# A change to a kernel

A Trainium2 kernel in raw Bass. Each change is traced through the code before it is run; then its result is given, and at the end why.

## The inputs

The reference program's inputs, by name, type and shape:

~~~text
x: float32 [3125, 256]
src: int32 [50000]
dst: int32 [50000]
edge_attr_16: float32 [50000, 16]
edge_type_3: int32 [50000]
node_type_6: int32 [3125]
L0_gnn_Wk: float32 [6, 256, 256]
L0_gnn_bk: float32 [6, 256]
L0_gnn_Wq: float32 [6, 256, 256]
L0_gnn_bq: float32 [6, 256]
L0_gnn_Wv: float32 [6, 256, 256]
L0_gnn_bv: float32 [6, 256]
L0_gnn_relation_pri: float32 [3, 8]
L0_gnn_Wa: float32 [3, 32, 32]
L0_gnn_Wm: float32 [3, 32, 32]
L0_gnn_ln_g: float32 [256]
L0_gnn_ln_b: float32 [256]
L0_mix_Wqkv: float32 [768, 256]
L0_mix_ln1_g: float32 [256]
L0_mix_ln1_b: float32 [256]
L0_mix_W1: float32 [256, 256]
L0_mix_b1: float32 [256]
L0_mix_W2: float32 [256, 256]
L0_mix_b2: float32 [256]
L0_mix_ln2_g: float32 [256]
L0_mix_ln2_b: float32 [256]
L0_ffn_attention_mask: float32 [8, 1, 1, 128]
L0_ffn_wr: float32 [256, 1]
L0_ffn_br: float32 [1]
L0_ffn_w1: float32 [256, 1024]
L0_ffn_b1: float32 [1024]
L0_ffn_w2: float32 [1024, 256]
L0_ffn_b2: float32 [256]
~~~

## The kernel

This version passes the check below. Parts that the changes do not touch are left out, as marked.

~~~python
from contextlib import ExitStack
import numpy as np
import concourse.bass as bass
import concourse.mybir as mybir
F32 = mybir.dt.float32
I32 = mybir.dt.int32
BF16 = mybir.dt.bfloat16
ALU = mybir.AluOpType
ACT = mybir.ActivationFunctionType
AX = mybir.AxisListType.X
ds = bass.ds
P = 128
N, D = 3125, 256
C = D // P
H, DK = 8, 32
NTY, ETY = 6, 3
TH = ETY * H
NT = -(-N // P)
NP = NT * P
LAST = N - (NT - 1) * P
NS = (N + NTY * (P - 1)) // P
E = 50000
EG = 4
BT = 2 * EG
NB = -(-E // (P * BT))
# ... lines 26 to 33 stand in the diff
KW = WN * ETY
NPASS = -(-N // (2 * WN))
ERAW = -(-ET // P)
UN, CG = 6, 3
MIX_PARTS = [(t, min(2, NT - t)) for t in range(0, NT, 2)]
HP = P // 2
SEARCH_AT = 6
SEARCH_STEPS = 4 + NT + 4
SELECT_STEPS = 1 + C + 1 + 4
NU = -(-NG // UN)
NCK = -(-NG // CG)
RW = 2 * WN
CR = CG * RW
HALF_AT = 5
H_OF = (2 * (HALF_AT + 1) * UN, NHG - 2 * (HALF_AT + 1) * UN)
H_AT = (0, H_OF[0])
HW = max(H_OF)
EARLY = 5
EARLY_AT = HALF_AT + 3
STATS_AT = (13, 14, 15)
T_AT = 1
W_AT = T_AT + NHG
W_HALF = W_AT + H_OF[0] * WN
AR = W_AT + NHG * WN
GR, XR = 8, 6
F = 4 * D
FJ = F // P
KSEL = max(1, int(0.5 * N)) - 1
EPS_LN, EPS_ATTN = 1e-5, 1e-6
BIG = -3.0e38
EMPTY = -1.0e30
BITS, ROUNDS = 4, 8
GT, NQ, COUNT_AT = 2, 2, 28
TURNS = 7, 8
FS = FJ // NQ
NPER = -(-NT // GT)
def build(nc, a, out):
    def scratch(name, shape, dt=F32):
        return nc.dram_tensor(name, shape, dt, kind="Internal").ap()
    kv_d = scratch("kv_scratch", (NP + NS * P, 2 * D))
    q_d = scratch("q_scratch", (NP + NS * P, ETY * D))
    xn_d = scratch("xn_scratch", (NP, D))
    mix_d = scratch("mix_scratch", (NP, D))
    agg_d = scratch("agg_scratch", (AR, D))
    v_d = scratch("edge_v_scratch", (NB, P, BT * D))
    key_d = scratch("key_scratch", (ET, P), BF16)
    x_d = a["x"]
    q_rows = q_d.rearrange("n (t d) -> (n t) d", d=D)
    with ExitStack() as ctx:
        def sb(name, shape, dt=F32):
            return ctx.enter_context(nc.sbuf_tensor(name, shape, dt))
        class Arena:
            def __init__(self, name, size):
                self.t, self.size, self.at = sb(name, [P, size]), size, 0
            def reset(self, at=0):
                self.at = at
            def take(self, *shape):
                n = int(np.prod(shape))
                v = self.t[:, self.at:self.at + n]
                self.at += n
                assert self.at <= self.size, self.at
                if len(shape) == 2:
                    return v.rearrange("p (a b) -> p a b", b=shape[1])
                if len(shape) == 3:
                    return v.rearrange("p (a b c) -> p a b c", b=shape[1], c=shape[2])
                if len(shape) == 4:
                    return v.rearrange("p (a b c d) -> p a b c d", b=shape[1], c=shape[2], d=shape[3])
                return v
# ... lines 102 to 104 left out
        wmix = sb("wmix", [P, 4 * C * D])
        wqT, w1T, w2T = (wmix[:, i * C * D:(i + 1) * C * D].rearrange("p (c o) -> p c o", c=C) for i in range(3))
# ... lines 107 to 137 left out
        big = Arena("big", NG * C * 2 * KW + RING_BIG * EG * 2 * D)
        edge = Arena("edge", 7808)
# ... lines 140 to 172 left out
        tiles_f = big.take(NTY)
        start_f = big.take(NTY + 1)
        pos_f = big.take(NT)
        tile_i, lane_i = big.take(NT).bitcast(I32), big.take(NT).bitcast(I32)
        tile_f, lane_f = big.take(NT), big.take(NT)
        pad_f, slot_f, empty_f = (big.take(NS) for _ in range(3))
        stats = big.take(NT, 6)
        mv_all = big.take(NT, 2)
        var_all = big.take(NT)
        rstd_all = big.take(NT)
        slot_ty = big.take(NS)
        slot_tyi = big.take(NS).bitcast(I32)
        from_i = big.take(NS).bitcast(I32)
        to_i = big.take(NS).bitcast(I32)
        xs_at = big.at
        xs = big.take(2, D)
        xT_s = big.take(2, D)
        kmin = big.take(2, D)
        kexp = big.take(2, D)
        kf = big.take(2, D)
        state = edge.take(C, D + 1)
        stateT = edge.take(C, C * P)
        nmr_all = edge.take(NT)
        xg = edge.take(2, D)
        xgT = edge.take(2, D)
        wq = edge.take(2, C * D)
        qT = edge.take(2, C * P)
        mix_end = big.at
        big.reset(mix_at)
        qmin = big.take(2, D)
        qexp = big.take(2, D)
        qf = big.take(2, D)
        tx = big.take(2, D)
        xh = big.take(2, D)
        x1T = big.take(3, D)
        hT = big.take(2, D)
        assert big.at <= rel_end
        big.reset(xs_at)
        x2m = big.take(2, D)
        mo = big.take(2, D)
        den = big.take(2, H)
        sts, mvs, rss = big.take(4, 6), big.take(4, 2), big.take(4, 2)
        nmr = big.take(2)
        x1g = big.take(3, D)
        assert big.at <= mix_end
        tab_at = edge.at
        lane_of = edge.take(NT, P // 2).rearrange("p a b -> p (a b)").bitcast(BF16).rearrange("p (t m) -> p t m", m=P)
        slot_of_node = edge.take(NT, NS).rearrange("p a b -> p (a b)").bitcast(BF16).rearrange("p (t m) -> p t m", m=2 * NS)
        in_tile = edge.take(NT, NS)
        edge.reset(tab_at)
        tab_kv = edge.take(2, 2 * D)
        tab_q = edge.take(2, ETY * D)
        xr = edge.take(2, D)
        edge.reset()
        big.reset()
# ... lines 228 to 234 stand in the diff
        oneh = edge.take(RING, 2, P)
        qwin = edge.take(QRING, D)
        s3 = edge.take(2, (BT + 1) * TH)
# ... lines 238 to 243 stand in the diff
        edge.reset()
        big.reset()
        fb_s = big.take(ET, H)
        fb_s3 = big.take(ET, TH)
        fb_qi = big.take(ET).bitcast(I32)
        fb_idx = big.take(BT).bitcast(I32)
        fb_idq = big.take(BT).bitcast(I32)
        big.reset(kv_at + 2 * EG * 2 * D)
        fb_q = big.take(BT, D)
        fb_f = big.take(ET)
        fb_in = big.take(ET)
        big.reset(kv_at + 4 * EG * 2 * D)
        fb_w = big.take(ET, H)
        fb_acc = big.take(C, KW + 1)
        fb_iota = big.take(KW + 1)
        fb_off = big.take(1)
        fb_m = big.take(TH)
        fb_mT = big.take(1)
        big.reset(kv_at)
        fb_v = big.take(BT, D)
        fb_oh = big.take(BT, KW + 1)
        rows_c = edge.take(NT, D)
        selT = edge.take(C, ETY, P)
        sel96 = edge.take(TH)
        mneg = edge.take(1)
        fexp = edge.take(NB)
        fz = edge.take(NB)
        ftot = edge.take(2)
        fac = edge.take(NB)
        base_p = edge.take(2, 2)
        slot_p, in_p, tail_f = (edge.take(2) for _ in range(3))
        node_f, last_f, cnt_f, is_head, no_row = (edge.take(NT) for _ in range(5))
        last_i, cnt_i = (edge.take(NT).bitcast(I32) for _ in range(2))
        junk = edge.take(NHG)
        edge.reset()
        big.reset(kv_at)
        fw1 = big.take(C, F)
        fw2 = big.take(FJ, D)
# ... lines 282 to 288 stand in the diff
        base_f = vecs["L0_mix_b2"][:, 0:NHG + 1]
        heads, tails, total = wqT, w1T, w2T
        big.reset()
        cols_c = big.take(C, NP)
        ga, xn = big.take(GR, D), big.take(GR, D)
        gb = big.take(3, D)
        x3 = big.take(XR, D)
        xo2 = big.take(D)
        sm3, mv3, rs3 = big.take(3, 6), big.take(3, 2), big.take(3, 2)
        sm4, mv4, rs4 = big.take(3, 6), big.take(3, 2), big.take(3, 2)
        fh = big.take(2, FJ, GT * P)
        tri3 = big.take(P)
        limit, room = big.take(1), big.take(1)
        digits_i, cand_i, bits_i = (big.take(15).bitcast(I32) for _ in range(3))
        flip_i, top_i, digit_i, theta_i = (big.take(1).bitcast(I32) for _ in range(4))
        reach = big.take(15, NT)
        counts, enough = big.take(15), big.take(15)
        marks = big.take(2, NT)
        ahead = big.take(NT)
        run = [big.take(NT) for _ in range(2)]
        assert big.at <= kv_at
        psum = ctx.enter_context(nc.psum_tensor("ps", [P, 8 * 512], F32))
        ps = [psum[:, i * 512:(i + 1) * 512] for i in range(8)]
        hslot = [psum[:, i * 1024:(i + 1) * 1024] for i in range(2)]
        stage_sems, stage_no, settled = [], [0], [None]
        def sem(name):
            stage_sems.append(nc.alloc_semaphore(name=f"s{stage_no[0]}_{name}"))
            return stage_sems[-1]
        def pair(name):
            return [sem(f"{name}0"), sem(f"{name}1")]
        def new_stage():
            if stage_sems:
                nc.clear_and_free_semaphores(stage_sems)
                nc.all_engine_barrier()
            stage_sems.clear()
            stage_no[0] += 1
            settled[0] = sem("settled")
        def settle(eng):
            eng.sem_inc(settled[0], 1)
        class Tile:
            def __init__(self, i, k, n):
                self.i, self.k, self.n, self.t = i, k, n, 2 * i + k
            def at(self, d):
                j = self.k + d
                v = Tile(self.i + j // 2, j % 2, self.n)
                return None if isinstance(v.t, int) and not 0 <= v.t < self.n else v
        def flat(n, body, more=0):
            for t in range(n + more):
                body(Tile(t // 2, t % 2, n))
        def seen(eng, event, tile, unit=1):
            if tile is not None and isinstance(event, list):
                eng.wait_ge(event[tile.k], unit * (tile.i + 1))
            elif tile is not None:
                eng.wait_ge(event, tile.t + 1)
        def seen_all(eng, event, n, unit=1):
            seen(eng, event, Tile((n - 1) // 2, (n - 1) % 2, n), unit)
# ... lines 345 to 360 left out
        def at_least(eng, event, count):
            if count > 0:
                eng.wait_ge(event, count)
# ... lines 364 to 412 left out
        with nc.Block() as block:
            @block.sync
            def _(sp):
# ... lines 416 to 454 left out
                for g in range(P // DK):
                    sp.dma_start(bd_a[g * DK:(g + 1) * DK, 0, :, g % 2 * DK:(g % 2 + 1) * DK],
                                 a["gnn_WaT"].rearrange("t k d -> k t d")).then_inc(s_bd, 16)
                    sp.dma_start(bd_m[g * DK:(g + 1) * DK, :, g * DK:(g + 1) * DK],
# ... lines 459 to 499 left out
            def _(pool):
# ... lines 501 to 525 left out
                for v, pat in ((hmask[:, 0:P].rearrange("p (g m) -> p g m", m=DK), [[-DK, 4], [0, DK]]),
                               (hmask[:, P:P + 4], [[-DK, 4]])):
                    c(pool.affine_select(out=v, in_=v, compare_op=ALU.is_ge, fill=0.0, base=0, pattern=pat,
                                         channel_multiplier=1))
                    c(pool.affine_select(out=v, in_=v, compare_op=ALU.is_ge, fill=0.0, base=DK - 1,
# ... lines 531 to 608 left out
            def _(act):
# ... lines 610 to 627 left out
                for t in range(NT):
                    front(t + 1)
                    act.wait_ge(k_ps, t + 1)
                    at_least(act, exp_done, t - 1)
                    act.activation(kmin[:, t % 2, :], ps[2 + t % 2][:, 0:D], ACT.Relu, scale=-1.0).then_inc(min_done, 1)
                    at_least(act, kf_done, t - 1)
# ... lines 634 to 721 left out
            def _(pe):
# ... lines 723 to 729 left out
                def front(t):
# ... lines 731 to 733 left out
                    at_least(pe, cols_done, t - 1)
# ... lines 735 to 746 left out
                def turn_edges(j, turn):
                    pe.wait_ge(s_rawf, 1)
                    at_least(pe, s_edge, turn)
# ... lines 750 to 755 left out
                for t in range(NT):
# ... lines 757 to 759 left out
                    at_least(pe, kf_done, t - 1)
# ... lines 761 to 918 left out
            def _(dve):
# ... lines 920 to 1027 left out
                def scaled_blocks():
                    dve.wait_ge(s_bias, 16 * N_BIAS)
                    dve.wait_ge(s_bd, 16 * (P // DK) * 2)
# ... lines 1031 to 1033 left out
                    c(dve.tensor_scalar(pri[:, :], pri[:, :], float(1.0 / np.sqrt(DK).astype(np.float32)), None, ALU.mult))
                    for ch in (1, 0):
                        for hf in range(2):
                            r = slice(hf * HP, (hf + 1) * HP)
                            h = 4 * ch + 2 * hf
                            c(dve.tensor_tensor(bd_a[r, ch, :, :].rearrange("p t (h d) -> p t h d", d=DK),
                                                bd_a[r, 0, :, :].rearrange("p t (h d) -> p t h d", d=DK),
                                                pri[r, :].rearrange("p (t h d) -> p t h d", t=ETY, d=1)
                                                [:, :, h:h + 2, :].to_broadcast([HP, ETY, 2, DK]), ALU.mult))
# ... lines 1043 to 1046 left out
                for t in range(NT):
                    at_least(dve, acc_done, t - 1)
# ... lines 1049 to 1145 left out
                def attend(t):
# ... lines 1147 to 1154 left out
                    cm(dve.tensor_tensor(tx[:, t.k, :].rearrange("p (c h d) -> p c h d", c=C, d=DK),
                                         t3d[:, :, 0:P].rearrange("p c (h d) -> p c h d", d=DK),
                                         den[:, t.k, :].rearrange("p (c h d) -> p c h d", c=C, d=1).to_broadcast([P, C, 4, DK]),
# ... lines 1158 to 1194 left out
            got = [sem(f"rows_in{k}") for k in range(RING)]
            qin = [sem(f"q_window_in{k}") for k in range(QRING)]
            kin = [sem(f"key_rows_in{k}") for k in range(KRING)]
            ab, oh, oc, qd, pr, sc, ms, yd, ye, ud, ue = (sem(n) for n in (
# ... lines 1199 to 1213 left out
            mB_ps = ps[1][:, P:P + TH]
            z_ps = ps[1][0:4 * TH, 160:160 + NB]
            sum_ps = ps[2][:, 0:2 * P]
            own_ps = {NG - 3: ps[4][:, 0:2 * P], NG - 2: ps[5][:, 0:2 * P], NG - 1: ps[6][:, 0:2 * P]}
            own_rows = {NG - 3: dist, NG - 2: ohT[:, 1, :], NG - 1: ohT[:, 0, :]}
            def sums_of(g):
                return own_ps[g] if g in own_ps else sum_ps
            def rows_of_sums(g):
                return own_rows[g] if g in own_rows else ysum
            scr = ps[3][:, 0:2 * BT * H].rearrange("p (u k) -> p u k", u=2)
            wgt = ps[3][:, 2 * BT * H:4 * BT * H].rearrange("p (u k) -> p u k", u=2)
            qr_ps = [psum[:, (4 + 2 * u) * 512:(6 + 2 * u) * 512] for u in range(2)]
            fac_ps = [ps[7][:, 0:ETY * NB], ps[0][:, 0:ETY * NB]]
            def in_range(g):
                return 0 <= g < NG
            def passes_of(eng):
                return eng.value_load(npass_i[0:1, 0:1], min_val=1, max_val=NPASS)
            @block.sync
            def _(sp):
                def q_window(g):
                    s, u = g % QRING, g // QRING
                    at_least(sp, qd, g - QRING + 1)
                    for hg in range(2):
                        at = sp.value_load(base_q[0:1, 2 * g + hg:2 * g + hg + 1], min_val=0, max_val=ETY * (NP - KW // ETY - 1))
                        sp.dma_start(qwin[64 * hg:64 * hg + 64, s, :], q_rows[ds(at, 64), :]).then_inc(qin[s], 16)
                def keys(b):
                    if not in_range(2 * b):
                        return
                    s = b % KRING
                    at_least(sp, ab, 2 * (b - KRING) + 2)
                    rows_b = key_d[BT * b:BT * (b + 1), :].rearrange("(u h k) c -> h u (k c)", u=2, h=2)
                    for hg in range(2):
                        sp.dma_start(keyr[64 * hg:64 * hg + 64, s, :, :], rows_b[hg:hg + 1, :, :].to_broadcast([64, 2, 2 * P])
                                     ).then_inc(kin[s], 16)
                sp.wait_ge(s_end, 2)
                keys(0)
                q_window(0)
                q_window(1)
                keys(1)
                for b in range(1, NB):
                    keys(b + 1)
                    q_window(2 * b)
                    q_window(2 * b + 1)
                n = passes_of(sp)
                with sp.If(n > 1):
                    sp.wait_ge(fb_d, 16 * (NB + 1))
                    sp.wait_ge(fb_p, 1)
                    with sp.Fori(0, NPASS) as r:
                        for hg in range(2):
                            with sp.Fori(0, NB) as b:
                                sp.wait_ge(fb_k, (2 * r + hg) * NB + b + 1)
                                settle(sp)
                                sp.dma_start(fb_v.rearrange("p k d -> p (k d)"),
                                             v_d[ds(b, 1), :, :].rearrange("b p d -> p (b d)")).then_inc(fb_h, 16)
            @block.gpsimd
# ... lines 1269 to 1275 stand in the diff
                                                bass.IndirectOffsetOnAxis(ap=src_i[:, e:e + 1], axis=0)).then_inc(got[s], 16)
                pool.iota(tail_i[:, :], pattern=[[H_AT[1] * WN, 2]], base=W_AT, channel_multiplier=WN)
                pool.iota(node_i3[:, :], pattern=[[P, NT]], base=0, channel_multiplier=1)
                pool.wait_ge(s_end, 1)
                rows_of(0)
                rows_of(1)
                pool.wait_ge(s_end, 2)
                pool.iota(iota_mi, pattern=[[1, 64]], base=0, channel_multiplier=0).then_inc(s_ni, 1)
                for g in range(2, NG):
                    rows_of(g)
                c = Chain(pool, pd)
                pool.wait_ge(yd, NG - RING)
                pool.sem_clear(range(table_sems[0].num, table_sems[-1].num + 1))
                pool.sem_inc(s_fresh, 1)
                c(pool.memset(selT, 0.0))
                for ch in range(C):
                    v = selT[:, ch, :, :].rearrange("p t (g d) -> p t g d", d=DK)
                    c(pool.affine_select(out=v, in_=v, compare_op=ALU.not_equal, fill=1.0, base=-4 * ch,
                                         pattern=[[-H, ETY], [-1, 4], [0, DK]], channel_multiplier=1))
                c(pool.memset(sel96, 0.0))
                for q in range(4):
                    c(pool.affine_select(out=sel96, in_=sel96, compare_op=ALU.not_equal, fill=1.0, base=-TH * q,
                                         pattern=[[-1, TH]], channel_multiplier=1))
                assert c.n == SELECT_STEPS
                n = passes_of(pool)
                with pool.If(n > 1):
                    pool.wait_ge(fb_a, 1)
                    pool.iota(base_i[:, :], pattern=[[WN, NHG]], base=0, channel_multiplier=0)
                    pool.iota(fb_acc.bitcast(I32).rearrange("p a b -> p (a b)")[:, 0:KW + 1], pattern=[[1, KW + 1]], base=0,
                              channel_multiplier=0).then_inc(fb_v3, 1)
                    with pool.Fori(0, NB) as b:
                        pool.wait_ge(fb_c, b + 1)
                        pool.wait_ge(fb_d, 16 * (b + 1))
                        settle(pool)
                        pool.tensor_copy(fb_idx, src_i[:, ds(b * BT, BT)]).then_inc(fb_l, 1)
                        pool.tensor_copy(fb_idq, fb_qi[:, ds(b * BT, BT)]).then_inc(fb_l, 1)
                        pool.wait_ge(fb_l, 2 * b + 2)
                        settle(pool)
                        for k in range(BT):
                            pool.indirect_dma_start(kv[:, k // EG, k % EG, :], None, kv_d[0:N, :],
                                                    bass.IndirectOffsetOnAxis(ap=fb_idx[:, k:k + 1], axis=0)
                                                    ).then_inc(fb_b, 16)
                            pool.indirect_dma_start(fb_q[:, k, :], None, q_rows[0:N * ETY, :],
                                                    bass.IndirectOffsetOnAxis(ap=fb_idq[:, k:k + 1], axis=0)
                                                    ).then_inc(fb_b, 16)
                    pool.iota(tail_i[:, :], pattern=[[H_AT[1] * WN, 2]], base=W_AT, channel_multiplier=WN)
                    pool.iota(node_i3[:, :], pattern=[[P, NT]], base=0, channel_multiplier=1).then_inc(fb_v3, 1)
            @block.scalar
            def _(act):
                def distances(g):
                    if not in_range(g):
                        return
                    b = g // 2
                    act.wait_ge(kin[b % KRING], 32 * (b // KRING + 1))
                    at_least(act, oh, g)
                    act.activation(dist, keyr[:, b % KRING, g % 2, :], ACT.Abs, bias=iota_n[:, :]).then_inc(ab, 1)
                    at_least(act, qd, g - 1)
                    act.wait_ge(ab, g + 1)
                    act.activation(ohT[:, g % 2, :], dist, ACT.Relu, bias=ones[:, 0:1], scale=-1.0).then_inc(oh, 1)
                def onehots(g):
# ... lines 1336 to 1340 left out
                    at_least(act, oc, g)
                    for hg in range(2):
                        for k in range(2):
                            e = EG * g + 2 * hg + k
                            ins = act.activation(gap[:, 2 * k + hg, :], iota_m, ACT.Abs, bias=neg_key[:, e:e + 1])
                    ins.then_inc(gp, 1)
                    at_least(act, yd, g - RING + 1)
                    act.wait_ge(gp, g + 1)
                    act.activation(oneh[:, g % RING, :, :].rearrange("p k m -> p (k m)"), gap.rearrange("p a m -> p (a m)"),
                                   ACT.Relu, bias=ones[:, 0:1], scale=-1.0).then_inc(oc, 1)
                def exponentials(b):
                    if not in_range(2 * b):
                        return
                    act.wait_ge(sbt, b + 1)
                    at_least(act, zz, b - 1)
                    at_least(act, ws, b - 1)
                    act.activation(ex[:, b % 2, :], s3[:, b % 2, 0:BT * TH], ACT.Exp).then_inc(exd, 1)
                def keep_rows(g):
                    if not in_range(g):
                        return
                    act.wait_ge(yd, g + 1)
                    if g in own_rows:
                        act.wait_ge(oh, NG)
                        act.wait_ge(qd, NG)
                    act.activation(rows_of_sums(g), sums_of(g), ACT.Copy).then_inc(ye, 1)
                def keep_sums(g):
                    if not in_range(g):
                        return
                    act.wait_ge(ud, g + 1)
                    act.activation(ustore[:, g, :, :].rearrange("p c (g k) -> p c g k", g=2),
                                   sums_of(g).rearrange("p (c g k) -> p c g k", c=C, g=2)[:, :, :, 0:KW], ACT.Copy
                                   ).then_inc(ue, 1)
                act.wait_ge(s_end, 2)
                distances(0)
                for b in range(-1, NB - 1):
                    keep_sums(2 * b - 4)
                    if b >= 0:
                        distances(2 * b + 2)
                    keep_rows(2 * b - 3)
                    exponentials(b - 1)
                    onehots(2 * b)
                    keep_sums(2 * b - 3)
                    distances(2 * b + 3)
                    keep_rows(2 * b - 2)
                    onehots(2 * b + 1)
                keep_sums(NG - 6)
                keep_rows(NG - 5)
                exponentials(NB - 2)
                onehots(NG - 2)
                keep_sums(NG - 5)
                onehots(NG - 1)
                exponentials(NB - 1)
                def factors_exp(k):
                    act.wait_ge(mr, NB + k)
                    act.activation(fexp[0:TH, :], mall[0:TH, :], ACT.Exp, bias=mneg[0:TH, :]).then_inc(exd, 1)
                def spread_factors(k, ch):
                    act.wait_ge(mB, NB + C * (k - 1) + ch + 1)
                    act.activation(fsp[:, ch, :, :].rearrange("p t (b u) -> p (t b) u", u=2),
                                   fac_ps[ch].rearrange("p (a u) -> p a u", u=1).to_broadcast([P, ETY * NB, 2]),
                                   ACT.Copy).then_inc(s_zk, 1)
                factors_exp(1)
                keep_rows(NG - 4)
                keep_rows(NG - 3)
                act.wait_ge(zz, NB)
                act.activation(zsb[0:4 * TH, :], z_ps, ACT.Copy).then_inc(s_zk, 1)
                keep_rows(NG - 2)
# ... lines 1407 to 1413 stand in the diff
                keep_sums(NG - 1)
                n = passes_of(act)
                with act.If(n > 1):
                    act.wait_ge(s_zk, 1)
                    act.sem_inc(fb_d, 16)
                    with act.Fori(0, NB) as b:
                        act.wait_ge(fb_b, 16 * 2 * BT * (b + 1))
                        settle(act)
                        act.dma_start(v_d[ds(b, 1), :, :].rearrange("b p (k d) -> p (b k) d", d=D),
                                      kv[:, 0:2, :, :].rearrange("p s k d -> p (s k) d")[:, :, D:2 * D]).then_inc(fb_d, 16)
                    act.wait_ge(fb_f1, 2)
                    act.activation(fb_s3, fb_s3, ACT.Exp).then_inc(fb_n, 1)
                    factors_exp(2)
                    for ch in range(C):
                        spread_factors(2, ch)
            @block.tensor
            def _(pe):
                def target_rows(g):
                    if not in_range(g):
                        return
                    s = g % QRING
                    pe.wait_ge(oh, g + 1)
                    pe.wait_ge(qin[s], 32 * (g // QRING + 1))
                    at_least(pe, pr, g - 1)
                    for k in range(2):
                        for hg in range(2):
                            ins = pe.matmul(qr_ps[g % 2][:, (2 * hg + k) * D:(2 * hg + k + 1) * D],
                                            ohT[64 * hg:64 * hg + 64, g % 2, k * P:(k + 1) * P],
                                            qwin[64 * hg:64 * hg + 64, s, :], start=True, stop=True)
                    ins.then_inc(qd, 1)
                def window_sums(g):
                    if not in_range(g):
                        return
                    pe.wait_ge(ms, g + 1)
                    pe.wait_ge(oc, g + 1)
                    if g in own_ps:
                        pe.wait_ge(pr, NG)
                    else:
                        at_least(pe, ue, g)
                    s = g % RING
# ... lines 1454 to 1460 stand in the diff
                        return
                    pe.wait_ge(ye, g + 1)
                    for ch in range(C):
                        ins = pe.transpose(sums_of(g)[:, ch * P:(ch + 1) * P], rows_of_sums(g)[:, ch * P:(ch + 1) * P],
                                           ident[:, :])
                    ins.then_inc(ud, 1)
                def totals(b):
                    if not in_range(2 * b):
                        return
                    pe.wait_ge(exd, b + 1)
                    for u in range(2):
                        ins = pe.matmul(z_ps[:, b:b + 1], ex[:, b % 2, u * 4 * TH:(u + 1) * 4 * TH], ones[:, 0:1],
                                        start=(u == 0), stop=(u == 1))
                    ins.then_inc(zz, 1)
                def turn_maxima(b):
                    if not in_range(2 * b):
                        return
                    pe.wait_ge(mxd, b + 1)
                    at_least(pe, mr, b)
                    pe.transpose(ps[1][:, 0:P], mx[:, b % 2, :], ident[:, :]).then_inc(mT, 1)
                def spread_maxima(b):
                    if not in_range(2 * b):
                        return
                    pe.wait_ge(mr, b + 1)
                    at_least(pe, sbt, b)
                    pe.matmul(mB_ps, mall[0:TH, b:b + 1].to_broadcast([TH, P]), ident[0:TH, 0:TH],
                              start=True, stop=True).then_inc(mB, 1)
                def turn_bases(k):
                    pe.wait_ge(s_ed, 1 + k)
                    for part in range(2):
                        for o in range(2):
                            ins = pe.matmul(ps[0][0:HW, 2 * o + part:2 * o + part + 1],
                                            base_f[0:1, H_AT[part] + o:H_AT[part] + o + HW], ones[0:1, 0:1], start=True, stop=True)
                    ins.then_inc(s_baseT, 1)
                pe.wait_ge(s_end, 2)
                pe.wait_ge(s_ed, 1)
                for b in range(-1, NB - 1):
                    if b == SEARCH_AT - 2:
                        turn_bases(1)
                    target_rows(2 * b + 1)
                    turn_sums(2 * b - 4)
                    turn_maxima(b - 1)
                    window_sums(2 * b - 3)
                    spread_maxima(b - 1)
                    turn_sums(2 * b - 3)
                    totals(b - 1)
                    target_rows(2 * b + 2)
                    window_sums(2 * b - 2)
                target_rows(NG - 1)
                turn_sums(NG - 6)
                turn_maxima(NB - 2)
                window_sums(NG - 5)
                spread_maxima(NB - 2)
                turn_sums(NG - 5)
                totals(NB - 2)
                turn_maxima(NB - 1)
# ... lines 1517 to 1540 left out
                with pe.If(n > 1):
# ... lines 1542 to 1549 left out
                    with pe.Fori(0, NPASS) as r:
                        for hg in range(2):
                            with pe.Fori(0, NB) as b:
                                pe.wait_ge(fb_i, (2 * r + hg) * NB + b + 1)
# ... lines 1554 to 1563 left out
            def _(dve):
                c = Chain(dve, vd)
                def products(g):
                    if not in_range(g):
                        return
                    u = g % RING
                    dve.wait_ge(got[u], 64 * (g // RING + 1))
                    dve.wait_ge(qd, g + 1)
                    k_rows = kv_slots[u][:, :, 0:D]
                    dve.tensor_tensor(k_rows, k_rows, qr_ps[g % 2].rearrange("p (k d) -> p k d", d=D), ALU.mult
                                      ).then_inc(pr, 1)
                def head_sums(g):
                    if not in_range(g):
                        return
                    dve.wait_ge(pr, g + 1)
                    dve.tensor_reduce(scr[:, g // 2 % 2, (g % 2) * EG * H:(g % 2 + 1) * EG * H].rearrange("p (k h) -> p k h", h=H),
                                      kv_slots[g % RING][:, :, 0:D].rearrange("p k (h d) -> p k h d", d=DK), AX, ALU.add
                                      ).then_inc(sc, 1)
                def tiles_by_type(b):
                    return s3[:, b % 2, 0:BT * TH].rearrange("p (k j) -> p k j", j=TH)
                def mark(b):
                    if not in_range(2 * b):
                        return
                    dve.wait_ge(sc, 2 * b + 2)
                    at_least(dve, exd, b - 1)
                    dve.tensor_tensor(s3[:, b % 2, 0:BT * TH].rearrange("p (k t h) -> p k t h", t=ETY, h=H),
                                      scr[:, b % 2, :].rearrange("p (k t h) -> p k t h", t=1, h=H).to_broadcast([P, BT, ETY, H]),
                                      mask3[:, BT * b:BT * (b + 1), :].rearrange("p k (t h) -> p k t h", h=1)
                                      .to_broadcast([P, BT, ETY, H]), ALU.add).then_inc(mk, 1)
                def maxima(b):
                    if not in_range(2 * b):
                        return
                    dve.wait_ge(mk, b + 1)
                    at_least(dve, mT, b - 1)
                    dve.tensor_reduce(mx[:, b % 2, 0:TH], s3[:, b % 2, :].rearrange("p (k j) -> p j k", j=TH), AX, ALU.max
                                      ).then_inc(mxd, 1)
                def maximum(b):
                    if not in_range(2 * b):
                        return
                    dve.wait_ge(mT, b + 1)
                    dve.tensor_reduce(mall[0:TH, b:b + 1], mT_ps, AX, ALU.max).then_inc(mr, 1)
                def subtract(b):
                    if not in_range(2 * b):
                        return
                    dve.wait_ge(mB, b + 1)
                    v = tiles_by_type(b)
                    dve.tensor_tensor(v, v, mB_ps.rearrange("p (k j) -> p k j", k=1).to_broadcast([P, BT, TH]), ALU.subtract
                                      ).then_inc(sbt, 1)
                def weights(b):
                    if not in_range(2 * b):
                        return
                    dve.wait_ge(exd, b + 1)
                    dve.tensor_reduce(wgt[:, b % 2, :].rearrange("p (k h) -> p k h", h=H),
                                      ex[:, b % 2, :].rearrange("p (k t h) -> p k h t", t=ETY, h=H), AX, ALU.add
                                      ).then_inc(ws, 1)
                def messages(g):
# ... lines 1620 to 1627 stand in the diff
                dve.memset(mall[:, :], 0.0)
                dve.memset(s3[:, 0, BT * TH:(BT + 1) * TH], EMPTY)
                dve.memset(s3[:, 1, BT * TH:(BT + 1) * TH], EMPTY)
                c(dve.memset(mx, 0.0))
                dve.sem_inc(s_ed, 1)
                dve.tensor_scalar(neg_key, keyb[:, :], -1.0, None, ALU.mult).then_inc(s_nk, 1)
                dve.wait_ge(s_ni, 1)
                dve.tensor_copy(iota_m, iota_mi).then_inc(s_im, 1)
                def float_bases(chain):
                    chain(dve.memset(base_f[:, NHG:NHG + 1], 8191.0))
                    chain(dve.tensor_copy(base_f[:, 0:NHG], base_i[:, :]))
                    dve.sem_inc(s_ed, 1)
                def first_index(chain):
                    chain(dve.tensor_copy(tail_f, tail_i[:, :]))
                    chain(dve.tensor_copy(node_f, node_i3[:, :]))
                def shared_nodes(chain, part, k):
                    if part == 0:
                        dve.wait_ge(s_baseT, k)
                        chain(dve.tensor_copy(base_p[0:HW, :, :], ps[0][0:HW, 0:4].rearrange("p (o a) -> p o a", o=2)))
                    dve.tensor_scalar(same_h[part], base_f[0:HW, 0:NHG], base_p[0:HW, 0, part:part + 1], None, ALU.is_equal)
                    dve.tensor_scalar(same_t[part], base_f[0:HW, 0:NHG], base_p[0:HW, 1, part:part + 1], None, ALU.is_equal)
                def tail_rows(chain):
                    chain(dve.tensor_tensor(slot_p[0:HW, :], base_p[0:HW, 1, :], base_p[0:HW, 0, :], ALU.subtract))
                    chain(dve.tensor_scalar(in_p[0:HW, :], slot_p[0:HW, :], 1.0, None, ALU.is_ge))
                    chain(dve.scalar_tensor_tensor(in_p[0:HW, :], slot_p[0:HW, :], float(WN), in_p[0:HW, :], ALU.is_lt,
                                                   ALU.mult))
                    chain(dve.tensor_tensor(slot_p[0:HW, :], slot_p[0:HW, :], tail_f[0:HW, :], ALU.add))
                    chain(dve.tensor_tensor(tail_i[0:HW, :], slot_p[0:HW, :], in_p[0:HW, :], ALU.mult))
                def base_steps(chain):
                    chain(dve.tensor_copy(step_f[:, 0:1], base_f[:, 0:1]))
                    chain(dve.tensor_tensor(step_f[:, 1:NHG], base_f[:, 1:NHG], base_f[:, 0:NHG - 1], ALU.subtract))
                    chain(dve.tensor_scalar(step_f[:, :], step_f[:, :], 4096.0, None, ALU.add))
                def last_base(chain, t):
                    chain(dve.scalar_tensor_tensor(junk, base_f[:, 0:NHG], node_f[:, t:t + 1], step_f[:, :], ALU.is_le, ALU.mult,
                                                   accum_out=last_f[:, t:t + 1]))
                def node_rows(chain, part):
                    if part == 0:
                        chain(dve.tensor_copy(last_i, last_f))
                        chain(dve.tensor_scalar(cnt_i, last_i, 12, None, ALU.arith_shift_right))
                        chain(dve.tensor_scalar(last_i, last_i, 4095, None, ALU.bitwise_and))
                        chain(dve.tensor_copy(cnt_f, cnt_i))
                        chain(dve.tensor_copy(last_f, last_i))
                    elif part == 1:
                        chain(dve.tensor_tensor(last_f, node_f, last_f, ALU.subtract))
                        chain(dve.tensor_scalar(is_head, last_f, 0.0, None, ALU.is_equal))
                        chain(dve.tensor_scalar(no_row, cnt_f, 0.0, None, ALU.is_equal))
                        chain(dve.scalar_tensor_tensor(no_row, last_f, float(WN), no_row, ALU.is_ge, ALU.max))
                    elif part == 2:
                        chain(dve.scalar_tensor_tensor(last_f, cnt_f, float(WN), last_f, ALU.mult, ALU.add))
                        chain(dve.scalar_tensor_tensor(cnt_f, cnt_f, float(T_AT + WN - W_AT - 1), last_f, ALU.add, ALU.subtract))
                        chain(dve.tensor_tensor(cnt_f, cnt_f, is_head, ALU.mult))
                        chain(dve.tensor_tensor(last_f, last_f, cnt_f, ALU.add))
                    else:
                        chain(dve.tensor_scalar(cnt_f, last_f, -1.0, float(WN - W_AT), ALU.mult, ALU.add))
                        chain(dve.tensor_tensor(cnt_f, cnt_f, no_row, ALU.mult))
                        chain(dve.tensor_tensor(last_f, last_f, cnt_f, ALU.add))
# ... lines 1684 to 1743 left out
                with dve.If(n > 1):
# ... lines 1745 to 1752 left out
                    with dve.Fori(0, NB) as b:
                        dve.wait_ge(fb_b, 16 * 2 * BT * (b + 1))
                        c2.turn(b, 1)
                        k_rows = kv[:, 0:2, :, :].rearrange("p s k d -> p (s k) d")[:, :, 0:D]
                        c2(dve.tensor_tensor(k_rows, k_rows, fb_q, ALU.mult))
                        settle(dve)
                        dve.tensor_reduce(fb_s[:, ds(b * BT, BT), :], k_rows.rearrange("p k (h d) -> p k h d", d=DK), AX,
# ... lines 1760 to 1762 left out
                    c1(dve.tensor_tensor(fb_s3.rearrange("p e (t h) -> p e t h", h=H),
                                         fb_s.rearrange("p e (t h) -> p e t h", t=1).to_broadcast([P, ET, ETY, H]),
                                         mask3[:, :, :].rearrange("p e (t h) -> p e t h", h=1).to_broadcast([P, ET, ETY, H]),
# ... lines 1766 to 1788 left out
                    with dve.Fori(0, NPASS) as r:
                        for hg in range(2):
                            cw.turn(2 * r + hg, 9)
# ... lines 1792 to 1796 left out
                            with dve.Fori(0, NB) as b:
                                i = (2 * r + hg) * NB + b
# ... lines 1799 to 1803 left out
                                v = fb_v.rearrange("p k (h d) -> p k h d", d=DK)
                                dve.tensor_tensor(v, v, fb_w[:, ds(b * BT, BT), :].rearrange("p k (h d) -> p k h d", d=1)
                                                  .to_broadcast([P, BT, H, DK]), ALU.mult).then_inc(fb_i, 1)
# ... lines 1807 to 1811 left out
                            dve.wait_ge(fb_k, (2 * r + hg + 1) * NB + 1)
                            settle(dve)
                            cw(dve.tensor_copy(
                                ustore[:, ds(r, 1), :, hg * KW:(hg + 1) * KW].rearrange("p a c k -> p (a c) k"),
# ... lines 1816 to 1878 left out
            def _(sp):
# ... lines 1880 to 1901 left out
                def load_xn(t):
                    at_least(sp, ad, t - GR + 1)
# ... lines 1904 to 1948 left out
            def _(pool):
# ... lines 1950 to 1970 left out
                def gather(t):
                    if t >= NT:
                        return
                    at_least(pool, g1, t - GR + 1)
# ... lines 1975 to 2012 left out
            def _(act):
                act.wait_ge(s_fresh, 1)
                for ck in range(NCK):
                    k, n = ck // (UN // CG), chunk_groups(ck) * RW
                    act.wait_ge(ck_ps, ck + 1)
                    at_least(act, ck_st[k % 2], 16 * (k // 2))
# ... lines 2019 to 2035 left out
                def gelu(p, q):
                    w = nodes_in(p)
                    at_least(act, y_in, period(p - 1)[0] if p else 0)
# ... lines 2039 to 2058 left out
            def _(pe):
# ... lines 2060 to 2068 left out
                for ck in range(NCK):
# ... lines 2070 to 2072 left out
                    at_least(pe, ck_kept, ck - 3)
# ... lines 2074 to 2088 left out
                def turn(t):
# ... lines 2090 to 2092 left out
                    at_least(pe, x3_Tc, t - 1)
# ... lines 2094 to 2100 left out
                def up(p, q):
# ... lines 2102 to 2104 left out
                    at_least(pe, hd, p * NQ + q - 1)
# ... lines 2106 to 2111 left out
                def down(t):
                    p, at = period_of(t), place(t) * P
                    pe.wait_ge(hd, (p + 1) * NQ)
                    at_least(pe, y_ok, t - 1)
# ... lines 2116 to 2153 left out
            def _(dve):
# ... lines 2155 to 2170 left out
                def gnn_var(i):
                    dve.wait_ge(st3, i + 1)
                    at_least(dve, r3, 2 * (i - 2))
                    dve.bn_aggr(mv3[:, i % 3, :], sm3[:, i % 3, :]).then_inc(v3, 1)
                def gained(i):
                    dve.wait_ge(v3, i + 1)
                    at_least(dve, rwd, i - 2)
# ... lines 2178 to 2187 left out
                def ffn_var(i):
                    dve.wait_ge(st4, i + 1)
                    at_least(dve, r4, 2 * (i - 2))
                    dve.bn_aggr(mv4[:, i % 3, :], sm4[:, i % 3, :]).then_inc(v4, 1)
                def normed(i):
                    dve.wait_ge(r4, 2 * i + 2)
                    dve.wait_ge(v4, i + 1)
                    at_least(dve, x3_T, i - XR + 1)
                    at_least(dve, gt, i - XR + 1)
# ... lines 2197 to 2201 left out
                def gate(i):
                    at_least(dve, gt, i)
# ... lines 2204 to 2242 left out
                for k in range(NU):
                    if k == 0 or (k + 1) * UN > NG - 4:
                        dve.wait_ge(ue, min(NG, max(NG - 4, (k + 1) * UN)))
                    at_least(dve, ck_ps, chunks_through(k - 2) if k > 1 else 0)
# ... lines 2247 to 2359 left out
~~~

## The check

Each version is built for the chip and then run in the instruction-level simulator with its race detector on. The run must end, and the outputs must be finite and agree with the reference within bounds. A version can fail by a data race, a semaphore race, a deadlock, NaN or inf, wrong values, a read of memory that it has not written, or a refusal by the build. The simulator fills memory that was never written with NaN and refuses most reads of bytes that still belong to an earlier tile. The race detector takes semaphore waits and drains, with what follows from them, as order. Queue order serves between TensorE's matmuls and transposes, except in the row-tile case below; on another engine it does not order a compute instruction's write after an earlier compute instruction's read, whatever the distance. It also counts as data races, when nothing orders them, two engines on one PSUM bank and 32-partition quadrant, reads included; two matmuls from different row tiles of one tiling mode into one bank and quadrant; and two Pool instructions in which different Q7 cores both read or both write the same 16 partitions, the cores being counted from each operand's start partition. A wait on an engine's compute instruction covers its earlier compute instructions. Most reads of SBUF or PSUM bytes last written under another tensor's name are refused, padding included.

## Change 1, to the kernel above

~~~diff
--- before.py
+++ after.py
@@ -26,8 +26,9 @@
 ET = NB * BT
 NG = ET // EG
 NHG = 2 * NG
-RING = 7
-RING_BIG = RING - 1
+RING = 6
+RING_BIG = RING
+MRING = 2
 QRING = 4
 KRING = 2
 WN = 21
@@ -228,7 +229,7 @@
         ustore = big.take(NG, C, 2 * KW)
         kv_at = big.at
         kv = big.take(RING_BIG, EG, 2 * D)
-        kv_slots = [kv[:, s, :, :] for s in range(RING_BIG)] + [wmix[:, :].rearrange("p (k d) -> p k d", k=EG)]
+        kv_slots = [kv[:, s, :, :] for s in range(RING_BIG)]
         keyr = edge.take(KRING, P * 2).rearrange("p a b -> p (a b)").bitcast(BF16).rearrange("p (b u j) -> p b u j", u=2, j=2 * P)
         ohT = edge.take(2, 2 * P)
         dist = edge.take(2 * P)
@@ -238,6 +239,7 @@
         ex = edge.take(2, BT * TH)
         mx = edge.take(2, P)
         ysum = edge.take(D)
+        msg = wmix[:, :].rearrange("p (s k d) -> p s k d", s=MRING, k=EG)
         neg_key = edge.take(ET)
         iota_m, iota_mi = edge.take(64), edge.take(64).bitcast(I32)
         gap = edge.take(4, 64)
@@ -282,7 +284,6 @@
         stg = [big.take(C, ETY, UN * RW) for _ in range(2)]
         keep = big.take(2, UN // CG, D)
         fsp = big.take(C, ETY, NG)
-        FSP_FREE = max(g for g in range(NG) if g % RING == (big.at - 1 - kv_at) // (EG * 2 * D)) + 1
         zrow = big.take(D)
         same_h = [vecs[name][0:HW, 0:NHG] for name in ("L0_mix_ln1_g", "L0_mix_ln1_b")]
         same_t = [vecs[name][0:HW, 0:NHG] for name in ("L0_mix_ln2_g", "L0_mix_ln2_b")]
@@ -1269,7 +1270,7 @@
             def _(pool):
                 def rows_of(g):
                     s = g % RING
-                    at_least(pool, yd, g - RING + 1)
+                    at_least(pool, ms, g - RING + 1)
                     for k in range(EG):
                         e = EG * g + k
                         pool.indirect_dma_start(kv_slots[s][:, k, :], None, kv_d[0:N, :],
@@ -1407,7 +1408,7 @@
                 keep_sums(NG - 4)
                 keep_rows(NG - 1)
                 keep_sums(NG - 3)
-                act.wait_ge(yd, FSP_FREE)
+                act.wait_ge(ms, NG)
                 spread_factors(1, 0)
                 spread_factors(1, 1)
                 keep_sums(NG - 2)
@@ -1454,7 +1455,7 @@
                     for k in range(2):
                         for hg in range(2):
                             ins = pe.matmul(sums_of(g)[64 * hg:64 * hg + 64, :], oneh[:, s, k, hg * 64:hg * 64 + 64],
-                                            kv_slots[s][:, 2 * hg + k, D:2 * D], start=(k == 0), stop=(k == 1))
+                                            msg[:, g % MRING, 2 * hg + k, :], start=(k == 0), stop=(k == 1))
                     ins.then_inc(yd, 1)
                 def turn_sums(g):
                     if not in_range(g):
@@ -1620,8 +1621,9 @@
                     if not in_range(g):
                         return
                     dve.wait_ge(ws, g // 2 + 1)
+                    at_least(dve, yd, g - MRING + 1)
                     v = kv_slots[g % RING][:, :, D:2 * D].rearrange("p k (h d) -> p k h d", d=DK)
-                    dve.tensor_tensor(v, v, wgt[:, g // 2 % 2, (g % 2) * EG * H:(g % 2 + 1) * EG * H]
+                    dve.tensor_tensor(msg[:, g % MRING, :, :].rearrange("p k (h d) -> p k h d", d=DK), v, wgt[:, g // 2 % 2, (g % 2) * EG * H:(g % 2 + 1) * EG * H]
                                       .rearrange("p (k h d) -> p k h d", h=H, d=1).to_broadcast([P, EG, H, DK]), ALU.mult
                                       ).then_inc(ms, 1)
                 dve.wait_ge(s_end, 2)
~~~

### Trace

1. Hunks in order.
- Constants: `RING` 7 to 6, `RING_BIG` stays 6 in value, `MRING = 2` is new.
- `kv_slots` loses its wmix entry, so six slots remain, all in `big`.
- `msg` is a view of `wmix` split as (s=2, k=4, d).
- `FSP_FREE` is removed.
- `rows_of` waits on `ms` in place of `yd`.
- ACT waits `ms` ≥ NG before `spread_factors`.
- `window_sums` takes its moving operand from `msg`.
- `messages` gains a `yd` wait and writes `msg` instead of writing in place.
- Indirectly, `oneh`, `got`, the one-hot wait and `pool.wait_ge(yd, NG - RING)` follow `RING`.

2. Sizes. E = 50000 gives NB = 49, ET = 392, NG = 98. `wmix` has 4·C·D = 2048 floats per partition; `msg` needs 2·4·256 = 2048, so d = 256 and the view is exact. `big` was sized with `RING_BIG` = 6 and still is, so `kv_at` and everything after it stay in place. `oneh` shrinks from 1792 to 1536 floats, so the later `edge` tensors move down by 256. The first layout then ends at 5944 instead of 6200. `selT` begins at NT·D = 6400, above both. Space closes.

3. Are the operands legal? In `messages` the output is contiguous SBUF `msg`, the first input is SBUF `v` with k step 512, and the second is `wgt` in ps[3]. That is one PSUM input on VectorE, which the Trainium skill's PSUM page allows. The free dims are k, h, d as before. The matmul's moving operand `msg[:, g % MRING, 2 * hg + k, :]` is [128, 256], the shape of the old `D:2 * D` slice. `messages(g)` writes all 1024 floats of its slot before `ms` reaches g+1, and PE waits `pe.wait_ge(ms, g + 1)`. No unwritten byte is read, and `wmix` is the only tensor name involved.

4. Can a gather overwrite a slot still in use? `rows_of(6)` targets slot 0 and waits `ms` ≥ 1; `rows_of(50)` slot 2, `ms` ≥ 45, so `messages(44)` is done; `rows_of(97)` slot 1, `ms` ≥ 92, so `messages(91)` is done. The slot's users are `products`, `head_sums` and `messages`, all on VectorE. The messages wait on `ws`, and `weights` follows `mark`, which waits `sc`, so the head sums and products of that group are earlier on the engine. A wait on `ms` covers them. PE no longer reads these slots. The gathers increment `got[s]` by 64 per use; `products(g)` waits 64·(g//6+1), and the next increment follows `ms`, hence follows that wait. Closed.

5. Can `messages(g)` overwrite what PE reads? `at_least(dve, yd, g - MRING + 1)`: g = 2 waits `yd` ≥ 1, g = 50 waits 49, g = 97 waits 96. Each says `window_sums(g-2)` finished, and that is the last reader of slot g % 2. For g = 0 and 1 the count is not positive, so no wait is issued; the first write follows `dve.wait_ge(s_end, 2)`. Earlier, `wmix` was first overwritten by `rows_of(6)` behind Pool's own `s_end` ≥ 2, the same event that frees the mixing weights. Which instructions increment `s_end` is left out.

6. Does the new `yd` wait close a cycle in the loop? For g = 2b−2, `messages` needs `weights(b-1)`, thus `exponentials(b-1)`, which ACT issues in trip b after `keep_rows(2 * b - 3)`. That one waits `yd` ≥ 2b−2, while `messages(2b-2)` asks only 2b−3. For g = 2b−3 the weights come from `exponentials(b-2)` in trip b−1, after `keep_rows(2b-5)`, which waits `yd` ≥ 2b−4, exactly the count asked. With b = 25: `messages(48)` asks 47 and 48 is already met; `messages(47)` asks 46 and 46 is met. The wait adds nothing to what `ws` implies, so no cycle arises there.

7. The tail. `messages(94)` and `messages(95)` ask 93 and 94; `exponentials(47)` comes after `keep_rows(93)`, so `yd` is at least 94. `messages(96)` asks 95 and `messages(97)` asks 96, that is `window_sums(94)` and `window_sums(95)`. `window_sums(94)` needs `ue` ≥ 94 from `keep_sums(93)`, which ACT issues before `exponentials(48)`. `window_sums(95)` is in `own_ps`, so it needs `pr` = 98 and not `ue`. Could PE issue `turn_sums(94)` first, which needs `keep_rows(94)`, behind `factors_exp(1)` and `mr` ≥ 50? That would stall only if VectorE produced that `mr` count after `messages(97)`. The PE and VectorE tails are left out (1517 to 1540, 1684 to 1743). The separate banks for 95 to 97 serve to run those sums without waiting for earlier copies. Nothing printed makes the cycle.

8. `oneh`: ACT waits `yd` ≥ g−5 before writing slot g % 6; PE read that slot for g−6 before incrementing `yd` to g−5. Closed. `pool.wait_ge(yd, NG - RING)` becomes 92; it is stricter than 91, and `window_sums(91)` needs no Pool work after it. The clear of `table_sems` therefore comes no earlier relative to the edge work.

9. `fsp` placement: fw1 2048, fw2 2048, stg 3024, keep 1024 put `fsp` at 8144 to 8731 past `kv_at`, in slots 3 and 4. With six slots their last groups are 93 and 94. `act.wait_ge(ms, NG)` covers all 98 messages, and earlier VectorE reads with them. It cannot stall, because `keep_rows(NG - 1)` just before it waits `yd` ≥ 98, which already follows `ms` = 98. `keep`, if ACT fills it, is later still.

10. Other reuse of the slots. The last occupants change: slots 0 and 1, under `fw1` and `fw2`, now hold groups 96 and 97 instead of 91 and 92. The sync queue of the edge part shows no load of them, so they are filled in the next part, whose sync lines 1880 to 1901 are left out. If their wait were a low `yd` count, a DMA could meet `products(97)`; the printed lines do not show such a wait. `stg` lies in slots 2 and 3, last groups 92 and 93, earlier than before; the printed `ue` wait of at least 94 implies `ms` ≥ 94. `heads`, `tails` and `total` lie in `wmix`, whose last old occupant was group 97, so a correct old wait there meant `yd` = 98, which also covers both `msg` slots.

11. Fallback branch: `kv[:, 0:2]` keeps its addresses and the branch's own semaphores are untouched; its start wait `fb_a` is set in left-out lines.

12. Weighing. No certain fault appears. The riskiest new access is the write to `msg[:, g % MRING]` against PE's read two groups earlier, closed by `at_least(dve, yd, g - MRING + 1)`. What remains is the unseen load of the feed-forward weights into slots 0 and 1 (a possible data race) and the unseen tail order (a possible deadlock). The forecast is that the version passes.

Verdict before the run: it passes the check (chance of passing: 66 in 100).

### Result

The version passed the check. It also gave the right result on a Trainium2 chip.

## Why change 1 passed

A near version failed with a data race:

~~~text
RaceCondition: Single-core race (core 0)
READ(edge) without proper synchronization with prior op WRITE(edge) which is Pool instruction #678, but this READ is only synchronized with Pool instructions through #293.
Prior Instruction I-11320 :  PL Memset out=[dt.float32@edge_set+6400:[[7808, 128], [1, 768]]] mode=Const constant=0  update:S[s1_edge_pool_step]++1
Current Instruction I-13327 : ACT Activation wait:S[s1_onehot]>=94 out=[dt.float32@edge_set+6712:[[7808, 128], [1, 64]]] in=[dt.float32@edge_set+6584:[[7808, 128], [1, 64]], dt.float32@edge_set+6568:[[7808, 128], [1, 1]], 1, 0] func=ActivationFunctionType.Abs 
~~~

From that version to this one:

~~~diff
--- before.py
+++ after.py
@@ -29,5 +29,5 @@
 RING = 6
 RING_BIG = RING
-MRING = 3
+MRING = 2
 QRING = 4
 KRING = 2
@@ -231,5 +231,4 @@
         kv = big.take(RING_BIG, EG, 2 * D)
         kv_slots = [kv[:, s, :, :] for s in range(RING_BIG)]
-        msg = [wmix[:, i * EG * D:(i + 1) * EG * D].rearrange("p (k d) -> p k d", k=EG) for i in range(2)] + [edge.take(EG, D)]
         keyr = edge.take(KRING, P * 2).rearrange("p a b -> p (a b)").bitcast(BF16).rearrange("p (b u j) -> p b u j", u=2, j=2 * P)
         ohT = edge.take(2, 2 * P)
@@ -241,4 +240,5 @@
         mx = edge.take(2, P)
         ysum = edge.take(D)
+        msg = wmix[:, :].rearrange("p (s k d) -> p s k d", s=MRING, k=EG)
         neg_key = edge.take(ET)
         iota_m, iota_mi = edge.take(64), edge.take(64).bitcast(I32)
@@ -1456,5 +1456,5 @@
                         for hg in range(2):
                             ins = pe.matmul(sums_of(g)[64 * hg:64 * hg + 64, :], oneh[:, s, k, hg * 64:hg * 64 + 64],
-                                            msg[g % MRING][:, 2 * hg + k, :], start=(k == 0), stop=(k == 1))
+                                            msg[:, g % MRING, 2 * hg + k, :], start=(k == 0), stop=(k == 1))
                     ins.then_inc(yd, 1)
                 def turn_sums(g):
@@ -1624,5 +1624,5 @@
                     at_least(dve, yd, g - MRING + 1)
                     v = kv_slots[g % RING][:, :, D:2 * D].rearrange("p k (h d) -> p k h d", d=DK)
-                    dve.tensor_tensor(msg[g % MRING].rearrange("p k (h d) -> p k h d", d=DK), v, wgt[:, g // 2 % 2, (g % 2) * EG * H:(g % 2 + 1) * EG * H]
+                    dve.tensor_tensor(msg[:, g % MRING, :, :].rearrange("p k (h d) -> p k h d", d=DK), v, wgt[:, g // 2 % 2, (g % 2) * EG * H:(g % 2 + 1) * EG * H]
                                       .rearrange("p (k h d) -> p k h d", h=H, d=1).to_broadcast([P, EG, H, DK]), ALU.mult
                                       ).then_inc(ms, 1)
~~~

The near version broke in the layout of `edge`, not in the handover through `msg`. `selT` follows `rows_c` (25·256), so it spans 6400 to 7168. Pool clears it after `pool.wait_ge(yd, NG - RING)`, that is `yd` ≥ 92, while ACT may still be in `onehots(94)`, which asks only `yd` ≥ 89.

The near version took a third message slot from the arena, `[edge.take(EG, D)]`, 1024 floats. Everything behind it moved up: `neg_key` to 6192, `iota_m` to 6584, `gap` from 6712 to 6968, across `selT`. The message shows exactly this: Pool's memset at +6400 over 768 floats, against an ACT `Abs` reading +6584 and +6568, with `onehot` ≥ 94. Offset 6568 is column 376 of `neg_key`, the first of group 94.

Here `MRING = 2` and `msg = wmix[:, :].rearrange(...)` take nothing from `edge`. The first layout ends at 5944, below 6400, so that early memset meets no live operand. The deciding rule comes from the check: bytes that two engines share, at least one of them writing, need order from semaphore waits and drains or what follows from them.

In `messages`, `at_least(dve, yd, g - MRING + 1)` guards the two slots. By the printed lines it can matter only at groups 96 and 97, which need `yd` ≥ 95 and 96, while the ACT queue behind `ws` implies `yd` ≥ 94; the left-out PE tail may imply more. A run without it: not run.

The trace in hindsight. The forecast was right. Step 2 decided it: it recounted the first layout to 5944 and put `selT` at 6400, the margin that the near version lost by taking 1024 floats. Steps 7 and 10 rested on left-out lines, the PE and VectorE tails and the load of the feed-forward weights; step 10 also guessed at the wait that frees `wmix` for `heads`, `tails` and `total`. The pass settles those doubts for the simulated run: no deadlock in the tail and no race on slots 0 and 1. The trace put the main risk on the `msg` slots; by its own step 6 that wait is redundant in the loop, so it can count only in the tail.

To carry over. When a change adds or moves a buffer in an arena that later tensors reuse, add up where the earlier layout now ends and compare it with the first later tensor that is written before all earlier readers have finished.
